# A change to a kernel

A Trainium2 kernel in raw Bass. Each change is traced through the code before it is run; then its result is given, and at the end why.

## The inputs

From the reference program:

~~~python
kernel_name = 'mk_sandwich_d1_jaxref_r8_d73b58'
~~~

The reference program's inputs, by name, type and shape:

~~~text
L0_attn_x: float32 [8, 1024, 128]
L0_attn_ln_w: float32 [2, 128]
L0_attn_ln_b: float32 [2, 128]
L0_attn_W_in: float32 [2, 128, 512]
L0_attn_b_in: float32 [2, 512]
L0_attn_conv_w: float32 [2, 256, 4]
L0_attn_conv_b: float32 [2, 256]
L0_attn_W_xproj: float32 [2, 256, 96]
L0_attn_W_dt: float32 [2, 64, 256]
L0_attn_b_dt: float32 [2, 256]
L0_attn_A_log: float32 [2, 256, 16]
L0_attn_D: float32 [2, 256]
L0_attn_W_out: float32 [2, 256, 128]
L0_attn_b_out: float32 [2, 128]
L0_attn_Wg: float32 [256, 128]
L0_attn_bg: float32 [128]
L0_attn_Wv: float32 [256, 128]
L0_attn_bv: float32 [128]
L0_ffn_router_w: float32 [128, 8]
L0_ffn_w1: float32 [8, 128, 512]
L0_ffn_b1: float32 [8, 512]
L0_ffn_w2: float32 [8, 512, 128]
L0_ffn_b2: float32 [8, 128]
L0_ffn_gamma: float32 [8, 128]
L0_ffn_beta: float32 [8, 128]
~~~

## The kernel

This version passes the check below. Parts that the changes do not touch are left out, as marked.

~~~python
from contextlib import ExitStack
import concourse.bass as bass
from concourse import mybir
F32 = mybir.dt.float32
F32R = mybir.dt.float32r
U32 = mybir.dt.uint32
ALU = mybir.AluOpType
ACT = mybir.ActivationFunctionType
P = 128
ROWS, STEPS, DM = 8, 1024, 128
DI, NS, RANK, TAPS = 256, 16, 64, 4
NH = DI // P
CH = 512
NCH = STEPS // CH
UNITS = 2 * NCH
CPG = P // NS
GPH = P // CPG
GROUPS = NH * GPH
SLOTS = UNITS * GROUPS
TILES = STEPS // P
PAD = TAPS - 1
HRING, XRING, DRING = 8, 8, 3
LAG = 4
EPS_IN, EPS_OUT = 1e-5, 1e-6
NE, FF = 8, 512
FT = FF // P
TC = 512
NTC = ROWS * STEPS // TC
TT = TC // P
class Signal:
    def __init__(self, ctx, nc, name, per):
        self.sem, self.per = ctx.enter_context(nc.semaphore(name)), per
    def at(self, row, count):
        value = row * self.per + count
        return max(value, 0) if isinstance(value, int) else value
def unit_of(u):
    return (0, u) if u < NCH else (1, 2 * NCH - 1 - u)
def group_of(g):
    half, j = divmod(g, GPH)
    tile, r = j % 4, j // 4
    jj = 4 * tile + r
    return half, jj, jj % 8, 2 * half + jj // 8, tile, r
def decay_buffer(s):
    if s >= DRING:
        return s % DRING, s - DRING
    return s, max(e for e in range(-DRING - 1, 0) if (SLOTS + e) % DRING == s)
AHEAD = [0] * 12 + [1, 2, 3, 4, 5, 5, 4, 3, 2, 1] + [0] * 10
def inputs_made(s):
    return range(s + 1 + AHEAD[(s - 1) % GROUPS], s + 2 + AHEAD[s % GROUPS])
def directed(ap, direction):
    return ap if direction == 0 else ap[:, ::-1]
def build(nc, x, ln_w, ln_b, W_in, b_in, conv_w, conv_b, W_xproj, W_dt, b_dt, A_log, Dp, W_out,
          b_out, Wg, bg, Wv, bv, router_w, w1, b1, w2, b2, gamma, beta, out):
    ctx = ExitStack()
    with ctx:
        x3_dram = nc.dram_tensor("x3_scratch", (ROWS * STEPS, DM), F32, kind="Internal").ap()
        ident = ctx.enter_context(nc.sbuf_tensor("ident", [P, P], F32))
        cols = ctx.enter_context(nc.sbuf_tensor("cols", [P, 124], F32))
        mhalf = ctx.enter_context(nc.sbuf_tensor("mhalf", [P, 8], F32))
# ... lines 60 to 64 left out
STACK_DMAS = 4 * 16
LOADS = 21 * 16
PREP_DVE = 39
C_LNW, C_LNB, C_BIN, C_CONVB, C_BDT, C_D, C_BOUT, C_BG, C_BV, C_B1, C_A = \
    0, 2, 4, 12, 16, 20, 24, 26, 27, 28, 60
def mamba(nc, ctx, ident, cols, mhalf, x, ln_w, ln_b, W_in, b_in, conv_w, conv_b, W_xproj, W_dt,
          b_dt, A_log, Dp, W_out, b_out, Wg, bg, Wv, bv, b1, x3_dram):
    def sb(name, shape, dt=F32):
        return ctx.enter_context(nc.sbuf_tensor(name, shape, dt))
    def pb(name, shape):
        return ctx.enter_context(nc.psum_tensor(name, shape, F32))
    def sig(name, per):
        return Signal(ctx, nc, name, per)
# ... lines 78 to 133 left out
    D = pb("D", [P, DRING, CH])
    U = pb("U", [P, 2, CH])
    Y = pb("Y", [P, CH])
    W = pb("W", [P, NH, CH])
# ... lines 138 to 144 left out
    sp_ticks, pool_ticks, dve_ticks = (sig(n, 0) for n in ("sp_ticks", "pool_ticks", "dve_ticks"))
# ... lines 146 to 213 left out
    def dram_row(view, b):
        return view[b] if isinstance(b, int) else view[bass.ds(b, 1), :, :, :].rearrange("o p t d -> (o p) t d")
# ... lines 216 to 218 left out
        def load(dst, src):
            sp.dma_start(dst, src).then_inc(loaded.sem, 16)
            load.n += 16
        load.n = 0
        for at, t in ((C_LNW, ln_w), (C_LNB, ln_b), (C_BIN, b_in), (C_CONVB, conv_b), (C_BDT, b_dt),
                      (C_D, Dp), (C_BOUT, b_out), (C_B1, b1)):
# ... lines 225 to 263 left out
        def load_residual(b):
            sp.dma_start(x3[:, :, :], dram_row(x_rows, b)).then_inc(xres_loaded.sem, 16)
# ... lines 266 to 336 left out
        def softplus_residue(b, u, half):
            pool.wait_ge(exp_ready.sem, exp_ready.at(b, u + 1))
            pool.wait_ge(back_ready.sem, back_ready.at(b, u + 1))
            nc.gpsimd.tensor_tensor(w1p[:, half, :], ex[:, half, :], w1p[:, half, :], ALU.subtract) \
                .then_inc(resid_ready.sem, 1)
# ... lines 342 to 347 left out
        def low_u(b, u, half):
            pool.wait_ge(uhi_ready.sem, uhi_ready.at(b, NH * u + half + 1))
            pool.wait_ge(ustack_loaded[half].sem, ustack_loaded[half].at(b, STACK_DMAS * u))
            nc.gpsimd.tensor_tensor(ulo[:, half, :], u2[:, half, :], uhi[:, half, :].bitcast(F32), ALU.subtract) \
                .then_inc(ulo_ready.sem, 1)
# ... lines 353 to 444 left out
        def evacuate_x2(b):
            act.wait_ge(x2_turned.sem, x2_turned.at(b, 1))
            act.wait_ge(z_mm.sem, z_mm.at(b, 0))
            nc.scalar.activation(x2T[:, PAD:PAD + STEPS], W[:, :, :].rearrange("p a t -> p (a t)"),
                                 ACT.Copy).then_inc(x2T_ready.sem, 1)
        def conv(b, u, half):
            d, _ = unit_of(u)
            act.wait_ge(xp_mm.sem, xp_mm.at(b, NH * u + half + 1))
            nc.scalar.activation(W[:, half, :], W[:, half, :], ACT.Identity,
                                 bias=cbias[:, 2 * d + half:2 * d + half + 1]).then_inc(conv_ready.sem, 1)
# ... lines 455 to 466 left out
        def tanh_z(b, u):
            act.wait_ge(z_ready.sem, z_ready.at(b, NH * (u + 1)))
            act.wait_ge(xp_ready.sem, xp_ready.at(b, NH * (u + 1)))
            nc.scalar.activation(th[:, :, :], W[:, :, :], ACT.Tanh, scale=0.5).then_inc(thz_ready.sem, 1)
        def take_dt(b, u):
            act.wait_ge(dt_mm.sem, dt_mm.at(b, u + 1))
            act.wait_ge(dp_mm.sem, dp_mm.at(b, NH * u))
            nc.scalar.activation(dtT[:, :], W[0:RANK, 0, :], ACT.Copy).then_inc(dt_ready.sem, 1)
        def take_b(b, u):
            act.wait_ge(b_mm.sem, b_mm.at(b, u + 1))
            act.wait_ge(dbx_ready.sem, dbx_ready.at(b, GROUPS * (u - 1)))
            nc.scalar.activation(Brep[:, u % 2, :], W[:, 0, :], ACT.Copy).then_inc(b_ready.sem, 1)
        def take_c(b, u):
            act.wait_ge(c_mm.sem, c_mm.at(b, u + 1))
            act.wait_ge(hc_ready.sem, hc_ready.at(b, GROUPS // 2 * (u - 1)))
            nc.scalar.activation(Crep[:, u % 2, :], W[:, 0, :], ACT.Copy).then_inc(c_ready.sem, 1)
# ... lines 483 to 490 left out
        def softplus_exp(b, u):
            act.wait_ge(abs_ready.sem, abs_ready.at(b, NH * (u + 1)))
            nc.scalar.activation(ex[:, :, :], ex[:, :, :], ACT.Exp, scale=-1.0).then_inc(exp_ready.sem, 1)
        def softplus_one(b, u):
            act.wait_ge(exp_ready.sem, exp_ready.at(b, u + 1))
            act.wait_ge(delta_ready.sem, delta_ready.at(b, NH * u))
            nc.scalar.activation(w1p[:, :, :], ex[:, :, :], ACT.Identity, bias=ones[:, 0:1]).then_inc(onep_ready.sem, 1)
        def softplus_back(b, u):
            act.wait_ge(onep_ready.sem, onep_ready.at(b, u + 1))
            nc.scalar.activation(w1p[:, :, :], w1p[:, :, :], ACT.Identity, bias=ones[:, 1:2]).then_inc(back_ready.sem, 1)
        def softplus_ln(b, u):
            act.wait_ge(u_ready.sem, u_ready.at(b, NH * u))
            act.wait_ge(dlo_ready.sem, dlo_ready.at(b, NH * u))
            nc.scalar.activation(lg[:, :, :], ex[:, :, :], ACT.Ln, bias=ones[:, 0:1]).then_inc(ln_ready.sem, 1)
        def split_delta(b, u, half):
            act.wait_ge(delta_ready.sem, delta_ready.at(b, NH * u + half + 1))
            act.wait_ge(dstack_loaded[half].sem, dstack_loaded[half].at(b, STACK_DMAS * u))
            nc.scalar.activation(dhi[:, half, :], lg[:, half, :], ACT.Copy).then_inc(dhi_ready.sem, 1)
        def split_u(b, u, half):
            act.wait_ge(u_ready.sem, u_ready.at(b, NH * u + half + 1))
            act.wait_ge(ustack_loaded[half].sem, ustack_loaded[half].at(b, STACK_DMAS * u))
            nc.scalar.activation(uhi[:, half, :], u2[:, half, :], ACT.Copy).then_inc(uhi_ready.sem, 1)
# ... lines 513 to 630 left out
    def _(dve):
        prep = made["prep_dve"].sem
        count = [0]
        def step(instruction):
            instruction.then_inc(prep, 1)
            count[0] += 1
            dve.wait_ge(prep, count[0])
# ... lines 638 to 690 left out
        def fix_edge(b, u, half):
            d, _ = unit_of(u)
            dve.wait_ge(conv_ready.sem, conv_ready.at(b, NH * u + half + 1))
            at = W[:, half, 0:3] if d == 0 else W[:, half, CH - 3:CH]
            nc.vector.tensor_tensor(at, at, edge[:, d, :, half], ALU.add).then_inc(edge_done.sem, 1)
# ... lines 696 to 707 left out
        def softplus_sum(b, u):
            dve.wait_ge(ln_ready.sem, ln_ready.at(b, u + 1))
            dve.wait_ge(relu_ready.sem, relu_ready.at(b, NH * (u + 1)))
            nc.vector.tensor_tensor(lg[:, :, :], lg[:, :, :], rl[:, :, :], ALU.add).then_inc(sp_sum.sem, 1)
# ... lines 712 to 754 left out
        def gated_sum(b, c):
            V = W[:, 1, :]
# ... lines 757 to 860 left out
        def turn(src, signal):
            for t in range(TILES):
                last = nc.tensor.transpose(W[:, t // 4, P * (t % 4):P * (t % 4) + P], src[:, t, :], ident[:, :])
            last.then_inc(signal.sem, 1)
        def turn_x2(b):
            pe.wait_ge(sz_ready.sem, sz_ready.at(b, 0))
            pe.wait_ge(x2_ready.sem, x2_ready.at(b, TILES))
            turn(tok, x2_turned)
# ... lines 869 to 919 left out
        def product_delta(b, u, half):
            d, _ = unit_of(u)
            pe.wait_ge(dt_ready.sem, dt_ready.at(b, u + 1))
            nc.tensor.matmul(W[:, half, :], Wdt[:, d, P * half:P * half + P], dtT[:, :],
                             start=True, stop=True).then_inc(dp_mm.sem, 1)
# ... lines 925 to 975 left out
        def turn_sum(b):
            pe.wait_ge(a4_ready.sem, a4_ready.at(b, NCH))
            turn(a4[:, :].rearrange("p (t d) -> p t d", d=DM), a4_turned)
# ... lines 979 to 1066 left out
def experts(nc, ctx, ident, cols, mhalf, router_w, w1, w2, b2, gamma, beta, x3_dram, out):
    def sb(name, shape, dt=F32):
        return ctx.enter_context(nc.sbuf_tensor(name, shape, dt))
    def sig(name, per):
        return Signal(ctx, nc, name, per)
    W1 = sb("W1", [P, NE, FF])
    W2 = sb("W2", [P, NE, FT, DM])
    w2mean = sb("w2mean", [P, NE, FT])
    gam = sb("gam", [P, NE, DM])
    router = sb("router", [P, NE])
    betad = sb("betad", [TT * NE, TT, DM])
    b2row = sb("b2row", [1, NE, DM])
    b2mean = sb("b2mean", [1, NE])
    ones1 = sb("ones1", [1, P])
    iota_i = sb("iota_i", [P, TT, NE], mybir.dt.int32)
    iota = sb("iota", [P, TT, NE])
    x3 = sb("x3c", [P, 2, TT, DM])
    xln = sb("xln", [P, 2, TT, DM])
    xlnT = sb("xlnT", [P, 2, TC])
    st = sb("st", [P, TT, 6])
    mv = sb("mv", [P, TT, 2])
    rs = sb("rs", [P, 2, TT])
# ... lines 1089 to 1095 left out
    gates = sb("gates", [P, 2, TT, NE])
    gT = sb("gT", [TT * NE, P])
    acc = sb("acc", [P, 2, TT, DM])
    hT = sb("hT", [P, 4, TC])
    sq = sb("sq", [P, 2, TT, DM])
    ssq = sb("ssq", [P, 2, TT])
    es = sb("es", [P, 2, 3, TT])
    wexp = sb("wexp", [P, 2, TT, DM])
# ... lines 1104 to 1106 left out
    Hb = ctx.enter_context(nc.psum_tensor("Hb", [P, 4, TC], F32))
    Ob = ctx.enter_context(nc.psum_tensor("Ob", [P, 2, TT, DM], F32))
    Ta = ctx.enter_context(nc.psum_tensor("Ta", [P, TC], F32))
    Tb = ctx.enter_context(nc.psum_tensor("Tb", [P, TC], F32))
    SMALL = (2 + TT) * 16
    JT = NE * FT
    sp_ticks, pool_ticks, dve_ticks = (sig(n, 0) for n in ("sp_ticks2", "pool_ticks2", "dve_ticks2"))
    small_loaded = sig("small_loaded", 0)
    w1_loaded = [sig(f"w1_{e}_loaded", 0) for e in range(NE)]
# ... lines 1116 to 1118 left out
    w2_centred = sig("w2_centred", 0)
    b2_step = sig("b2_step", 0)
    beta_zero = sig("beta_zero", 0)
    const2 = sig("const2", 0)
# ... lines 1123 to 1125 left out
    xln_ready = sig("xln_ready", TT)
    xln_turned = sig("xln_turned", 1)
    xlnT_ready = sig("xlnT_ready", 1)
    logits_mm = sig("logits_mm", 1)
    logits_ready = sig("logits_ready", 1)
    top_ready = sig("top_ready", TT)
    topi_ready = sig("topi_ready", TT)
# ... lines 1133 to 1141 left out
    acc_ready = sig("acc_ready", 1)
    h_mm = sig("h_mm", JT)
    gelu_ready = sig("gelu_ready", JT)
    o_mm = sig("o_mm", JT)
    res_ready = sig("res_ready", NE)
    ssq_ready = sig("ssq_ready", NE * TT)
    evar_ready = sig("evar_ready", NE)
    erstd_ready = sig("erstd_ready", NE)
    escale_ready = sig("escale_ready", NE)
    wexp_ready = sig("wexp_ready", NE * TT)
    acc_added = sig("acc_added", NE)
# ... lines 1153 to 1159 left out
    def at(view, c):
        return view[c] if isinstance(c, int) else view[bass.ds(c, 1), :, :, :].rearrange("o p t d -> (o p) t d")
    def chunks(eng, prepare, body):
        prepare(0, 0)
        body(0, 0, True, False)
        body(1, 1, True, True)
        with eng.Fori(1, NTC // 2 - 1) as pair:
            body(pair * 2, 0, True, True)
            body(pair * 2 + 1, 1, True, True)
        body(NTC - 2, 0, True, True)
        body(NTC - 1, 1, False, True)
    block = ctx.enter_context(nc.Block())
    @block.sync
    def _(sp):
        sp.dma_start(x3[:, 0], x3_v[0]).then_inc(x3c_loaded[0].sem, 16)
        sp.dma_start(router[:, :], router_w).then_inc(small_loaded.sem, 16)
        sp.dma_start(b2row[:, :, :], b2.rearrange("(o e) d -> o e d", o=1)).then_inc(b2_loaded.sem, 16)
        sp.dma_start(W1[:, 0, :], w1[0]).then_inc(w1_loaded[0].sem, 16)
        sp.dma_start(W2[:, 0], w2[0].rearrange("(f p) d -> p f d", p=P)).then_inc(w2_loaded[0].sem, 16)
        sp.dma_start(gam[:, :, :].rearrange("p e d -> p (e d)"),
                     gamma.rearrange("(o e) d -> o (e d)", o=1).to_broadcast([P, NE * DM])) \
            .then_inc(small_loaded.sem, 16)
        sp.wait_ge(beta_zero.sem, 1)
        for t in range(TT):
            sp.dma_start(betad[NE * t:NE * t + NE, t, :], beta).then_inc(small_loaded.sem, 16)
        for e in range(1, NE):
            sp.dma_start(W1[:, e, :], w1[e]).then_inc(w1_loaded[e].sem, 16)
            sp.dma_start(W2[:, e], w2[e].rearrange("(f p) d -> p f d", p=P)).then_inc(w2_loaded[e].sem, 16)
        def load_x3(c, p):
            sp.wait_ge(final_ready.sem, final_ready.at(c, -1))
            sp.sem_inc(sp_ticks.sem, 1)
            sp.dma_start(x3[:, p], at(x3_v, c)).then_inc(x3c_loaded[p].sem, 16)
        def store(c, p):
            sp.wait_ge(final_ready.sem, final_ready.at(c, 1))
            sp.sem_inc(sp_ticks.sem, 1)
            sp.dma_start(at(out_v, c), acc[:, p]).then_inc(stored[p].sem, 16)
        def body(c, p, has_next, has_last):
            if has_next:
                load_x3(c + 1, 1 - p)
            if has_last:
                store(c - 1, 1 - p)
        chunks(nc.sync, lambda c, p: None, body)
        store(NTC - 1, 1)
        for p in range(2):
            sp.wait_ge(stored[p].sem, stored[p].at(NTC, 0))
    @block.gpsimd
    def _(pool):
        nc.gpsimd.memset(betad[:, :, :], 0.0).then_inc(beta_zero.sem, 1)
        nc.gpsimd.memset(ones1[:, :], 1.0).then_inc(const2.sem, 1)
        nc.gpsimd.iota(iota_i[:, :, :], pattern=[[0, TT], [1, NE]], base=0, channel_multiplier=0) \
            .then_inc(const2.sem, 1)
        def rstd(var, ve, r, scale, eps, done, c):
            nc.gpsimd.tensor_scalar(ve, var, scale, eps, ALU.mult, ALU.add).then_inc(done.sem, 1)
            pool.wait_ge(done.sem, done.at(c, 1))
            nc.gpsimd.tensor_tensor(r, ve, mhalf[:, 0:TT], ALU.pow).then_inc(done.sem, 1)
        def prepare(c, p):
            pool.wait_ge(stats_done.sem, stats_done.at(c, 2 * TT))
            pool.sem_inc(pool_ticks.sem, 1)
            rstd(mv[:, :, 1], rs[:, 0, :], rs[:, 1, :], 1.0, EPS_IN, rstd_done, c)
        def body(c, p, has_next, has_last):
            for e in range(NE):
                q = e % 2
                pool.wait_ge(ssq_ready.sem, ssq_ready.at(c, TT * (e + 1)))
                pool.sem_inc(pool_ticks.sem, 1)
                nc.gpsimd.tensor_scalar(es[:, q, 0, :], ssq[:, q, :], 1.0 / DM, EPS_OUT, ALU.mult, ALU.add) \
                    .then_inc(evar_ready.sem, 1)
                pool.wait_ge(evar_ready.sem, evar_ready.at(c, e + 1))
                pool.wait_ge(escale_ready.sem, escale_ready.at(c, e - 1))
                nc.gpsimd.tensor_tensor(es[:, q, 1, :], es[:, q, 0, :], mhalf[:, 0:TT], ALU.pow) \
                    .then_inc(erstd_ready.sem, 1)
                pool.wait_ge(wexp_ready.sem, wexp_ready.at(c, TT * (e + 1)))
                if e == 0:
                    pool.wait_ge(acc_ready.sem, acc_ready.at(c, 1))
                pool.wait_ge(acc_added.sem, acc_added.at(c, e))
                nc.gpsimd.tensor_tensor(acc[:, p], acc[:, p], wexp[:, q], ALU.add).then_inc(acc_added.sem, 1)
                if e == 0 and has_last:
                    pool.wait_ge(stats2_done.sem, stats2_done.at(c - 1, 2 * TT))
                    pool.sem_inc(pool_ticks.sem, 1)
                    rstd(mv2[:, :, 1], rs2[:, 0, :], rs2[:, 1, :], 1.0, EPS_IN, rstd2_done, c - 1)
                if e == 2 and has_next:
                    prepare(c + 1, 1 - p)
        chunks(nc.gpsimd, prepare, body)
        pool.wait_ge(stats2_done.sem, stats2_done.at(NTC - 1, 2 * TT))
        rstd(mv2[:, :, 1], rs2[:, 0, :], rs2[:, 1, :], 1.0, EPS_IN, rstd2_done, NTC - 1)
    @block.scalar
    def _(act):
        def take_xlnT(c, p):
            act.wait_ge(xln_turned.sem, xln_turned.at(c, 1))
            act.wait_ge(h_mm.sem, h_mm.at(c, -JT))
            nc.scalar.activation(xlnT[:, p, :], Ta[:, :], ACT.Copy).then_inc(xlnT_ready.sem, 1)
        def gate_tanh(c, p):
            act.wait_ge(gap_ready.sem, gap_ready.at(c, 1))
            nc.scalar.activation(gap[:, :], gap[:, :], ACT.Tanh, scale=0.5).then_inc(gtanh_ready.sem, 1)
        def take_gT(c, p):
            act.wait_ge(gates_turned.sem, gates_turned.at(c, 1))
            act.wait_ge(beta_mm.sem, beta_mm.at(c, 0))
            nc.scalar.activation(gT[:, :], Tb[0:TT * NE, 128:256], ACT.Copy).then_inc(gT_ready.sem, 1)
        def take_beta(c, p):
            act.wait_ge(beta_mm.sem, beta_mm.at(c, 1))
            act.wait_ge(stored[p].sem, stored[p].at(c, -8 * p))
            nc.scalar.activation(acc[:, p].rearrange("p t d -> p (t d)"), Ta[:, :], ACT.Copy) \
                .then_inc(acc_ready.sem, 1)
        def prepare(c, p):
            take_xlnT(c, p)
            gate_tanh(c, p)
            take_gT(c, p)
            take_beta(c, p)
        def gelu(c, t):
            act.wait_ge(h_mm.sem, h_mm.at(c, t + 1))
            act.wait_ge(o_mm.sem, o_mm.at(c, t + 1 - 4))
            e, f = divmod(t, FT)
            at = C_B1 + FT * e + f
            nc.scalar.activation(hT[:, t % 4, :], Hb[:, t % 4, :], ACT.Gelu, bias=cols[:, at:at + 1]) \
                .then_inc(gelu_ready.sem, 1)
        def squares(c, e):
            q = e % 2
            act.wait_ge(res_ready.sem, res_ready.at(c, e + 1))
            act.wait_ge(evar_ready.sem, evar_ready.at(c, e - 1))
            act.wait_ge(ssq_ready.sem, ssq_ready.at(c, TT * (e - 1)))
            for i in range(TT):
                nc.scalar.activation(sq[:, q, i, :], Ob[:, q, i, :], ACT.Square, accum_out=ssq[:, q, i:i + 1]) \
                    .then_inc(ssq_ready.sem, 1)
        def body(c, p, has_next, has_last):
            for t in range(JT):
                e, f = divmod(t, FT)
                gelu(c, t)
                if f == 2 and e > 0:
                    squares(c, e - 1)
                if has_next:
                    if t == 18:
                        take_xlnT(c + 1, 1 - p)
                    if t == 26:
                        gate_tanh(c + 1, 1 - p)
                    if t == 29:
                        take_gT(c + 1, 1 - p)
                    if t == 31:
                        take_beta(c + 1, 1 - p)
            squares(c, NE - 1)
        chunks(nc.scalar, prepare, body)
    @block.vector
    def _(dve):
        dve.wait_ge(const2.sem, 2)
        nc.vector.tensor_copy(iota[:, :, :], iota_i[:, :, :]).then_inc(b2_step.sem, 1)
        dve.wait_ge(b2_loaded.sem, 16)
        nc.vector.reduce_sum(b2mean[:, :], b2row[:, :, :], axis=mybir.AxisListType.X).then_inc(b2_step.sem, 1)
        dve.wait_ge(b2_step.sem, 2)
        nc.vector.tensor_scalar(b2mean[:, :], b2mean[:, :], 1.0 / DM, None, ALU.mult).then_inc(b2_step.sem, 1)
        dve.wait_ge(b2_step.sem, 3)
        nc.vector.tensor_tensor(b2row[:, :, :], b2row[:, :, :],
                                b2mean[:, :].rearrange("p (e o) -> p e o", o=1).to_broadcast([1, NE, DM]),
                                ALU.subtract).then_inc(b2_step.sem, 1)
        def centre(e):
            dve.wait_ge(w2_loaded[e].sem, 16)
            m = w2mean[:, e, :]
            nc.vector.reduce_sum(m, W2[:, e], axis=mybir.AxisListType.X).then_inc(w2_summed.sem, 1)
            dve.wait_ge(w2_summed.sem, 2 * e + 1)
            nc.vector.tensor_scalar(m, m, 1.0 / DM, None, ALU.mult).then_inc(w2_summed.sem, 1)
            dve.wait_ge(w2_summed.sem, 2 * e + 2)
            nc.vector.tensor_tensor(W2[:, e], W2[:, e],
                                    m.rearrange("p (f o) -> p f o", o=1).to_broadcast([P, FT, DM]),
                                    ALU.subtract).then_inc(w2_centred.sem, 1)
        def norm(c, p):
            dve.wait_ge(x3c_loaded[p].sem, x3c_loaded[p].at(c, 16 - 8 * p))
            dve.wait_ge(rstd_done.sem, rstd_done.at(c, 0))
            dve.wait_ge(xln_ready.sem, xln_ready.at(c, 0))
            for t in range(TT):
                nc.vector.bn_stats(st[:, t, :], x3[:, p, t, :]).then_inc(stats_done.sem, 1)
            dve.wait_ge(stats_done.sem, stats_done.at(c, TT))
            dve.sem_inc(dve_ticks.sem, 1)
            for t in range(TT):
                nc.vector.bn_aggr(mv[:, t, :], st[:, t, :]).then_inc(stats_done.sem, 1)
        def make_xln(c, p):
            dve.wait_ge(rstd_done.sem, rstd_done.at(c, 2))
            dve.wait_ge(stats_done.sem, stats_done.at(c, 2 * TT))
            dve.wait_ge(res_ready.sem, res_ready.at(c, -NE))
            for t in range(TT):
                nc.vector.tensor_scalar(xln[:, p, t, :], x3[:, p, t, :], mv[:, t, 0:1], rs[:, 1, t:t + 1],
                                        ALU.subtract, ALU.mult).then_inc(xln_ready.sem, 1)
        def top2(c, p):
            dve.wait_ge(logits_mm.sem, logits_mm.at(c, 1))
            dve.wait_ge(topi_ready.sem, topi_ready.at(c, 0))
            nc.vector.tensor_copy(logits[:, :, :].rearrange("p t e -> p (t e)"), Tb[:, 0:TT * NE]) \
                .then_inc(logits_ready.sem, 1)
            dve.wait_ge(logits_ready.sem, logits_ready.at(c, 1))
            dve.sem_inc(dve_ticks.sem, 1)
            for t in range(TT):
                nc.vector.max(top[:, t, :], logits[:, t, :]).then_inc(top_ready.sem, 1)
            dve.wait_ge(top_ready.sem, top_ready.at(c, TT))
            dve.sem_inc(dve_ticks.sem, 1)
            for t in range(TT):
                nc.vector.max_index(topi[:, t, :], top[:, t, :], logits[:, t, :]).then_inc(topi_ready.sem, 1)
            dve.wait_ge(gw_ready.sem, gw_ready.at(c, 0))
            nc.vector.tensor_tensor(gap[:, :], top[:, :, 0], top[:, :, 1], ALU.subtract).then_inc(gap_ready.sem, 1)
            dve.wait_ge(topi_ready.sem, topi_ready.at(c, TT))
            dve.wait_ge(gates_ready.sem, gates_ready.at(c, 0))
            nc.vector.tensor_copy(topf[:, :, :], topi[:, :, 0:2]).then_inc(topf_ready.sem, 1)
            dve.wait_ge(topf_ready.sem, topf_ready.at(c, 1))
            for k in range(2):
                nc.vector.tensor_tensor(pick[:, k], iota[:, :, :],
                                        topf[:, :, k:k + 1].to_broadcast([P, TT, NE]), ALU.is_equal) \
                    .then_inc(pick_step.sem, 1)
        def make_gates(c, p):
            dve.wait_ge(gtanh_ready.sem, gtanh_ready.at(c, 1))
            nc.vector.tensor_scalar(gw[:, 0, :], gap[:, :], 0.5, 0.5, ALU.mult, ALU.add).then_inc(gw_ready.sem, 1)
            nc.vector.tensor_scalar(gw[:, 1, :], gap[:, :], -0.5, 0.5, ALU.mult, ALU.add).then_inc(gw_ready.sem, 1)
            dve.wait_ge(gw_ready.sem, gw_ready.at(c, 2))
            dve.wait_ge(pick_step.sem, pick_step.at(c, 2))
            for k in range(2):
                nc.vector.tensor_tensor(pick[:, k], pick[:, k],
                                        gw[:, k, :].rearrange("p (t o) -> p t o", o=1).to_broadcast([P, TT, NE]),
                                        ALU.mult).then_inc(pick_step.sem, 1)
            dve.wait_ge(pick_step.sem, pick_step.at(c, 4))
            dve.wait_ge(escale_ready.sem, escale_ready.at(c, -NE))
            dve.wait_ge(gates_turned.sem, gates_turned.at(c, -1))
            nc.vector.tensor_tensor(gates[:, p], pick[:, 0], pick[:, 1], ALU.add).then_inc(gates_ready.sem, 1)
        def add_residual(c, e, p):
            q = e % 2
            dve.wait_ge(o_mm.sem, o_mm.at(c, FT * (e + 1)))
            nc.vector.tensor_tensor(Ob[:, q], Ob[:, q], xln[:, p], ALU.add).then_inc(res_ready.sem, 1)
        def scale(c, e, p):
            q = e % 2
            dve.wait_ge(erstd_ready.sem, erstd_ready.at(c, e + 1))
            if e == 0:
                dve.wait_ge(gates_ready.sem, gates_ready.at(c, 1))
            nc.vector.tensor_tensor(es[:, q, 2, :], es[:, q, 1, :], gates[:, p, :, e], ALU.mult) \
                .then_inc(escale_ready.sem, 1)
            dve.wait_ge(escale_ready.sem, escale_ready.at(c, e + 1))
            dve.wait_ge(acc_added.sem, acc_added.at(c, e - 1))
            for t in range(TT):
                nc.vector.scalar_tensor_tensor(wexp[:, q, t, :], Ob[:, q, t, :], es[:, q, 2, t:t + 1],
                                               gam[:, e, :], ALU.mult, ALU.mult).then_inc(wexp_ready.sem, 1)
        def stats_last(c, p):
            dve.wait_ge(acc_added.sem, acc_added.at(c, NE))
            dve.wait_ge(rstd2_done.sem, rstd2_done.at(c, 0))
            dve.wait_ge(y_ready.sem, y_ready.at(c, 0))
            for t in range(TT):
                nc.vector.bn_stats(st2[:, t, :], acc[:, p, t, :]).then_inc(stats2_done.sem, 1)
            dve.wait_ge(stats2_done.sem, stats2_done.at(c, TT))
            dve.sem_inc(dve_ticks.sem, 1)
            for t in range(TT):
                nc.vector.bn_aggr(mv2[:, t, :], st2[:, t, :]).then_inc(stats2_done.sem, 1)
        def finish(c, p):
            dve.wait_ge(rstd2_done.sem, rstd2_done.at(c, 2))
            dve.wait_ge(stats2_done.sem, stats2_done.at(c, 2 * TT))
            for t in range(TT):
                nc.vector.tensor_scalar(acc[:, p, t, :], acc[:, p, t, :], mv2[:, t, 0:1], rs2[:, 1, t:t + 1],
                                        ALU.subtract, ALU.mult).then_inc(y_ready.sem, 1)
            dve.wait_ge(y_ready.sem, y_ready.at(c, TT))
            nc.vector.tensor_tensor(acc[:, p], acc[:, p], x3[:, p], ALU.add).then_inc(final_ready.sem, 1)
        def prepare(c, p):
            norm(c, p)
            make_xln(c, p)
            centre(0)
            top2(c, p)
            make_gates(c, p)
        def body(c, p, has_next, has_last):
            for e in range(NE):
                if isinstance(c, int) and c == 0 and e < NE - 1:
                    if e == 0:
                        centre(1)
                    if e + 2 < NE:
                        centre(e + 2)
                add_residual(c, e, p)
                if e > 0:
                    scale(c, e - 1, p)
                if e == 0 and has_last:
                    scale(c - 1, NE - 1, 1 - p)
                    stats_last(c - 1, 1 - p)
                if e == 1 and has_last:
                    finish(c - 1, 1 - p)
                if has_next:
                    if e == 2:
                        norm(c + 1, 1 - p)
                    if e == 3:
                        make_xln(c + 1, 1 - p)
                    if e == 5:
                        top2(c + 1, 1 - p)
                    if e == 6:
                        make_gates(c + 1, 1 - p)
        chunks(nc.vector, prepare, body)
        scale(NTC - 1, NE - 1, 1)
        stats_last(NTC - 1, 1)
        finish(NTC - 1, 1)
    @block.tensor
    def _(pe):
        def turn_xln(c, p):
            pe.wait_ge(xln_ready.sem, xln_ready.at(c, TT))
            pe.wait_ge(acc_ready.sem, acc_ready.at(c, 0))
            for t in range(TT):
                last = nc.tensor.transpose(Ta[:, P * t:P * t + P], xln[:, p, t, :], ident[:, :])
            last.then_inc(xln_turned.sem, 1)
        def route(c, p):
            pe.wait_ge(xlnT_ready.sem, xlnT_ready.at(c, 1))
            pe.wait_ge(gT_ready.sem, gT_ready.at(c, 0))
            for t in range(TT):
                last = nc.tensor.matmul(Tb[:, NE * t:NE * t + NE], xlnT[:, p, P * t:P * t + P], router[:, :],
                                        start=True, stop=True)
            last.then_inc(logits_mm.sem, 1)
        def turn_gates(c, p):
            pe.wait_ge(gates_ready.sem, gates_ready.at(c, 1))
            nc.tensor.transpose(Tb[0:TT * NE, 128:256], gates[:, p].rearrange("p t e -> p (t e)"), ident[:, :]) \
                .then_inc(gates_turned.sem, 1)
        def add_beta(c, p):
            pe.wait_ge(gT_ready.sem, gT_ready.at(c, 1))
            nc.tensor.matmul(Ta[:, :], gT[:, :], betad[:, :, :].rearrange("k t d -> k (t d)"),
                             start=True, stop=True).then_inc(beta_mm.sem, 1)
        def prepare(c, p):
            turn_xln(c, p)
            pe.wait_ge(small_loaded.sem, SMALL)
            route(c, p)
            turn_gates(c, p)
            add_beta(c, p)
        def hidden(c, t, p):
            e, f = divmod(t, FT)
            if isinstance(c, int) and c == 0 and f == 0:
                pe.wait_ge(w1_loaded[e].sem, 16)
            if t == 0:
                pe.wait_ge(xlnT_ready.sem, xlnT_ready.at(c, 1))
            pe.wait_ge(gelu_ready.sem, gelu_ready.at(c, t + 1 - 4))
            nc.tensor.matmul(Hb[:, t % 4, :], W1[:, e, P * f:P * f + P], xlnT[:, p, :], start=True, stop=True) \
                .then_inc(h_mm.sem, 1)
        def outputs(c, t, p):
            e, f = divmod(t, FT)
            q = e % 2
            if f == 0:
                if isinstance(c, int) and c == 0:
                    pe.wait_ge(w2_centred.sem, e + 1)
                    pe.wait_ge(b2_step.sem, 4)
                pe.wait_ge(wexp_ready.sem, wexp_ready.at(c, TT * (e - 1)))
                nc.tensor.matmul(Ob[:, q].rearrange("p t d -> p (t d)"), ones1[:, :],
                                 b2row[:, e:e + 1, :].to_broadcast([1, TT, DM]), start=True, stop=False,
                                 skip_group_check=True)
            pe.wait_ge(gelu_ready.sem, gelu_ready.at(c, t + 1))
            for i in range(TT):
                last = nc.tensor.matmul(Ob[:, q, i, :], hT[:, t % 4, P * i:P * i + P], W2[:, e, f, :],
                                        start=False, stop=(f == FT - 1), skip_group_check=True)
            last.then_inc(o_mm.sem, 1)
        def body(c, p, has_next, has_last):
            hidden(c, 0, p)
            hidden(c, 1, p)
            for t in range(JT):
                if t + 2 < JT:
                    hidden(c, t + 2, p)
                outputs(c, t, p)
                if has_next:
                    if t == 17:
                        turn_xln(c + 1, 1 - p)
                    if t == 20:
                        route(c + 1, 1 - p)
                    if t == 28:
                        turn_gates(c + 1, 1 - p)
                    if t == 30:
                        add_beta(c + 1, 1 - p)
        chunks(nc.tensor, prepare, body)
_INS = ['L0_attn_x', 'L0_attn_ln_w', 'L0_attn_ln_b', 'L0_attn_W_in', 'L0_attn_b_in', 'L0_attn_conv_w',
        'L0_attn_conv_b', 'L0_attn_W_xproj', 'L0_attn_W_dt', 'L0_attn_b_dt', 'L0_attn_A_log', 'L0_attn_D',
# ... lines 1516 to 1518 left out
def kernel(**inputs):
# ... lines 1520 to 1524 left out
    for name in _INS:
        a = np.ascontiguousarray(inputs[name])
        arrays[f"in_{name}"] = a
        args.append(nc.dram_tensor(f"in_{name}", a.shape, mybir.dt.from_np(a.dtype), kind="ExternalInput").ap())
    out = nc.dram_tensor("out_0", (ROWS, STEPS, DM), F32, kind="ExternalOutput").ap()
# ... lines 1530 to 1533 left out
~~~

## The check

Each version is built for the chip and then run in the instruction-level simulator with its race detector on. The run must end, and the outputs must be finite and agree with the reference within bounds. A version can fail by a data race, a semaphore race, a deadlock, NaN or inf, wrong values, a read of memory that it has not written, or a refusal by the build. The simulator fills memory that was never written with NaN and refuses most reads of bytes that still belong to an earlier tile.

## Change 1, to the kernel above

~~~diff
--- before.py
+++ after.py
@@ -1069,20 +1069,31 @@
         return ctx.enter_context(nc.sbuf_tensor(name, shape, dt))
     def sig(name, per):
         return Signal(ctx, nc, name, per)
+    HB = 4
+    LEAD = 3
     W1 = sb("W1", [P, NE, FF])
     W2 = sb("W2", [P, NE, FT, DM])
+    W1hi = sb("W1hi", [P, NE, FF], F32R)
+    W1lo = sb("W1lo", [P, NE, FF], F32R)
+    W2hi = sb("W2hi", [P, NE, FT, DM], F32R)
+    W2lo = sb("W2lo", [P, NE, FT, DM], F32R)
+    b2hi = sb("b2hi", [1, NE, DM], F32R)
+    b2lo = sb("b2lo", [1, NE, DM], F32R)
     w2mean = sb("w2mean", [P, NE, FT])
     gam = sb("gam", [P, NE, DM])
     router = sb("router", [P, NE])
     betad = sb("betad", [TT * NE, TT, DM])
     b2row = sb("b2row", [1, NE, DM])
     b2mean = sb("b2mean", [1, NE])
-    ones1 = sb("ones1", [1, P])
+    ones_f = sb("ones_f", [1, P])
+    ones1 = sb("ones1", [1, P], F32R)
     iota_i = sb("iota_i", [P, TT, NE], mybir.dt.int32)
     iota = sb("iota", [P, TT, NE])
     x3 = sb("x3c", [P, 2, TT, DM])
     xln = sb("xln", [P, 2, TT, DM])
-    xlnT = sb("xlnT", [P, 2, TC])
+    xlnT = sb("xlnT", [P, TC])
+    xhi = sb("xhi", [P, 2, TC], F32R)
+    xlo = sb("xlo", [P, 2, TC], F32R)
     st = sb("st", [P, TT, 6])
     mv = sb("mv", [P, TT, 2])
     rs = sb("rs", [P, 2, TT])
@@ -1096,7 +1107,9 @@
     gates = sb("gates", [P, 2, TT, NE])
     gT = sb("gT", [TT * NE, P])
     acc = sb("acc", [P, 2, TT, DM])
-    hT = sb("hT", [P, 4, TC])
+    hT = sb("hT", [P, HB, TC])
+    hhi = sb("hhi", [P, HB, TC], F32R)
+    hlo = sb("hlo", [P, HB, TC], F32R)
     sq = sb("sq", [P, 2, TT, DM])
     ssq = sb("ssq", [P, 2, TT])
     es = sb("es", [P, 2, 3, TT])
@@ -1126,6 +1139,14 @@
     xln_ready = sig("xln_ready", TT)
     xln_turned = sig("xln_turned", 1)
     xlnT_ready = sig("xlnT_ready", 1)
+    xhi_ready = sig("xhi_ready", 1)
+    xlo_ready = sig("xlo_ready", 1)
+    w1hi_ready = sig("w1hi_ready", 0)
+    w1lo_ready = sig("w1lo_ready", 0)
+    w2hi_ready = sig("w2hi_ready", 0)
+    w2lo_ready = sig("w2lo_ready", 0)
+    hhi_ready = [sig(f"hhi{k}_ready", JT // 2) for k in range(2)]
+    hlo_ready = sig("hlo_ready", JT)
     logits_mm = sig("logits_mm", 1)
     logits_ready = sig("logits_ready", 1)
     top_ready = sig("top_ready", TT)
@@ -1205,7 +1226,7 @@
     @block.gpsimd
     def _(pool):
         nc.gpsimd.memset(betad[:, :, :], 0.0).then_inc(beta_zero.sem, 1)
-        nc.gpsimd.memset(ones1[:, :], 1.0).then_inc(const2.sem, 1)
+        nc.gpsimd.memset(ones_f[:, :], 1.0).then_inc(const2.sem, 1)
         nc.gpsimd.iota(iota_i[:, :, :], pattern=[[0, TT], [1, NE]], base=0, channel_multiplier=0) \
             .then_inc(const2.sem, 1)
         def rstd(var, ve, r, scale, eps, done, c):
@@ -1216,37 +1237,60 @@
             pool.wait_ge(stats_done.sem, stats_done.at(c, 2 * TT))
             pool.sem_inc(pool_ticks.sem, 1)
             rstd(mv[:, :, 1], rs[:, 0, :], rs[:, 1, :], 1.0, EPS_IN, rstd_done, c)
+        def high(c, t):
+            pool.wait_ge(gelu_ready.sem, gelu_ready.at(c, t + 1))
+            pool.sem_inc(pool_ticks.sem, 1)
+            pool.wait_ge(o_mm.sem, o_mm.at(c, t + 1 - HB))
+            pool.sem_inc(pool_ticks.sem, 1)
+            nc.gpsimd.tensor_copy(hhi[:, t % HB, :], hT[:, t % HB, :]).then_inc(hhi_ready[0].sem, 1)
+        def rstd_expert(c, e):
+            q = e % 2
+            pool.wait_ge(ssq_ready.sem, ssq_ready.at(c, TT * (e + 1)))
+            pool.sem_inc(pool_ticks.sem, 1)
+            nc.gpsimd.tensor_scalar(es[:, q, 0, :], ssq[:, q, :], 1.0 / DM, EPS_OUT, ALU.mult, ALU.add) \
+                .then_inc(evar_ready.sem, 1)
+            pool.wait_ge(evar_ready.sem, evar_ready.at(c, e + 1))
+            pool.wait_ge(escale_ready.sem, escale_ready.at(c, e - 1))
+            nc.gpsimd.tensor_tensor(es[:, q, 1, :], es[:, q, 0, :], mhalf[:, 0:TT], ALU.pow) \
+                .then_inc(erstd_ready.sem, 1)
+        def accumulate(c, e, p):
+            pool.wait_ge(wexp_ready.sem, wexp_ready.at(c, TT * (e + 1)))
+            if e == 0:
+                pool.wait_ge(acc_ready.sem, acc_ready.at(c, 1))
+            pool.wait_ge(acc_added.sem, acc_added.at(c, e))
+            nc.gpsimd.tensor_tensor(acc[:, p], acc[:, p], wexp[:, e % 2], ALU.add).then_inc(acc_added.sem, 1)
         def body(c, p, has_next, has_last):
-            for e in range(NE):
-                q = e % 2
-                pool.wait_ge(ssq_ready.sem, ssq_ready.at(c, TT * (e + 1)))
-                pool.sem_inc(pool_ticks.sem, 1)
-                nc.gpsimd.tensor_scalar(es[:, q, 0, :], ssq[:, q, :], 1.0 / DM, EPS_OUT, ALU.mult, ALU.add) \
-                    .then_inc(evar_ready.sem, 1)
-                pool.wait_ge(evar_ready.sem, evar_ready.at(c, e + 1))
-                pool.wait_ge(escale_ready.sem, escale_ready.at(c, e - 1))
-                nc.gpsimd.tensor_tensor(es[:, q, 1, :], es[:, q, 0, :], mhalf[:, 0:TT], ALU.pow) \
-                    .then_inc(erstd_ready.sem, 1)
-                pool.wait_ge(wexp_ready.sem, wexp_ready.at(c, TT * (e + 1)))
-                if e == 0:
-                    pool.wait_ge(acc_ready.sem, acc_ready.at(c, 1))
-                pool.wait_ge(acc_added.sem, acc_added.at(c, e))
-                nc.gpsimd.tensor_tensor(acc[:, p], acc[:, p], wexp[:, q], ALU.add).then_inc(acc_added.sem, 1)
-                if e == 0 and has_last:
+            for t in range(0, JT, 2):
+                high(c, t)
+                if t % FT == 0 and t >= 8:
+                    rstd_expert(c, (t - 8) // FT)
+                elif t in (0, 4) and has_last:
+                    rstd_expert(c - 1, NE - 2 + t // FT)
+                if t % FT == 2 and t >= 10:
+                    accumulate(c, (t - 10) // FT, p)
+                elif t in (2, 6) and has_last:
+                    accumulate(c - 1, NE - 2 + t // FT, 1 - p)
+                if t == 10 and has_last:
                     pool.wait_ge(stats2_done.sem, stats2_done.at(c - 1, 2 * TT))
                     pool.sem_inc(pool_ticks.sem, 1)
                     rstd(mv2[:, :, 1], rs2[:, 0, :], rs2[:, 1, :], 1.0, EPS_IN, rstd2_done, c - 1)
-                if e == 2 and has_next:
+                if t == 18 and has_next:
                     prepare(c + 1, 1 - p)
         chunks(nc.gpsimd, prepare, body)
+        for e in (NE - 2, NE - 1):
+            rstd_expert(NTC - 1, e)
+            accumulate(NTC - 1, e, 1)
         pool.wait_ge(stats2_done.sem, stats2_done.at(NTC - 1, 2 * TT))
         rstd(mv2[:, :, 1], rs2[:, 0, :], rs2[:, 1, :], 1.0, EPS_IN, rstd2_done, NTC - 1)
     @block.scalar
     def _(act):
         def take_xlnT(c, p):
             act.wait_ge(xln_turned.sem, xln_turned.at(c, 1))
+            act.wait_ge(logits_mm.sem, logits_mm.at(c, 0))
+            act.wait_ge(xlo_ready.sem, xlo_ready.at(c, 0))
+            nc.scalar.activation(xlnT[:, :], Ta[:, :], ACT.Copy).then_inc(xlnT_ready.sem, 1)
             act.wait_ge(h_mm.sem, h_mm.at(c, -JT))
-            nc.scalar.activation(xlnT[:, p, :], Ta[:, :], ACT.Copy).then_inc(xlnT_ready.sem, 1)
+            nc.scalar.activation(xhi[:, p, :], Ta[:, :], ACT.Copy).then_inc(xhi_ready.sem, 1)
         def gate_tanh(c, p):
             act.wait_ge(gap_ready.sem, gap_ready.at(c, 1))
             nc.scalar.activation(gap[:, :], gap[:, :], ACT.Tanh, scale=0.5).then_inc(gtanh_ready.sem, 1)
@@ -1262,15 +1306,17 @@
         def prepare(c, p):
             take_xlnT(c, p)
             gate_tanh(c, p)
-            take_gT(c, p)
-            take_beta(c, p)
         def gelu(c, t):
             act.wait_ge(h_mm.sem, h_mm.at(c, t + 1))
-            act.wait_ge(o_mm.sem, o_mm.at(c, t + 1 - 4))
+            act.wait_ge(hlo_ready.sem, hlo_ready.at(c, t + 1 - HB))
             e, f = divmod(t, FT)
-            at = C_B1 + FT * e + f
-            nc.scalar.activation(hT[:, t % 4, :], Hb[:, t % 4, :], ACT.Gelu, bias=cols[:, at:at + 1]) \
+            bias = cols[:, C_B1 + FT * e + f:C_B1 + FT * e + f + 1]
+            nc.scalar.activation(hT[:, t % HB, :], Hb[:, t % HB, :], ACT.Gelu, bias=bias) \
                 .then_inc(gelu_ready.sem, 1)
+            if t % 2:
+                act.wait_ge(o_mm.sem, o_mm.at(c, t + 1 - HB))
+                nc.scalar.activation(hhi[:, t % HB, :], Hb[:, t % HB, :], ACT.Gelu, bias=bias) \
+                    .then_inc(hhi_ready[1].sem, 1)
         def squares(c, e):
             q = e % 2
             act.wait_ge(res_ready.sem, res_ready.at(c, e + 1))
@@ -1281,21 +1327,28 @@
                     .then_inc(ssq_ready.sem, 1)
         def body(c, p, has_next, has_last):
             for t in range(JT):
-                e, f = divmod(t, FT)
                 gelu(c, t)
-                if f == 2 and e > 0:
-                    squares(c, e - 1)
-                if has_next:
-                    if t == 18:
-                        take_xlnT(c + 1, 1 - p)
-                    if t == 26:
-                        gate_tanh(c + 1, 1 - p)
-                    if t == 29:
-                        take_gT(c + 1, 1 - p)
-                    if t == 31:
-                        take_beta(c + 1, 1 - p)
-            squares(c, NE - 1)
+                if t % FT == 3 and t >= 7:
+                    squares(c, (t - 7) // FT)
+                elif t == 3 and has_last:
+                    squares(c - 1, NE - 1)
+                if t == 0:
+                    take_gT(c, p)
+                if t == 6:
+                    take_beta(c, p)
+                if t == 24 and has_next:
+                    take_xlnT(c + 1, 1 - p)
+                if t == 29 and has_next:
+                    gate_tanh(c + 1, 1 - p)
+        def high_weights(e):
+            act.wait_ge(w1_loaded[e].sem, 16)
+            nc.scalar.activation(W1hi[:, e, :], W1[:, e, :], ACT.Copy).then_inc(w1hi_ready.sem, 1)
+            act.wait_ge(w2_centred.sem, e + 1)
+            nc.scalar.activation(W2hi[:, e], W2[:, e], ACT.Copy).then_inc(w2hi_ready.sem, 1)
+        for e in range(NE):
+            high_weights(e)
         chunks(nc.scalar, prepare, body)
+        squares(NTC - 1, NE - 1)
     @block.vector
     def _(dve):
         dve.wait_ge(const2.sem, 2)
@@ -1308,6 +1361,20 @@
         nc.vector.tensor_tensor(b2row[:, :, :], b2row[:, :, :],
                                 b2mean[:, :].rearrange("p (e o) -> p e o", o=1).to_broadcast([1, NE, DM]),
                                 ALU.subtract).then_inc(b2_step.sem, 1)
+        dve.wait_ge(const2.sem, 2)
+        nc.vector.tensor_copy(ones1[:, :], ones_f[:, :]).then_inc(b2_step.sem, 1)
+        dve.wait_ge(b2_step.sem, 5)
+        nc.vector.tensor_copy(b2hi[:, :, :], b2row[:, :, :]).then_inc(b2_step.sem, 1)
+        dve.wait_ge(b2_step.sem, 6)
+        nc.vector.tensor_tensor(b2lo[:, :, :], b2row[:, :, :], b2hi[:, :, :].bitcast(F32), ALU.subtract) \
+            .then_inc(b2_step.sem, 1)
+        def low_weights(e):
+            dve.wait_ge(w1hi_ready.sem, e + 1)
+            nc.vector.tensor_tensor(W1lo[:, e, :], W1[:, e, :], W1hi[:, e, :].bitcast(F32), ALU.subtract) \
+                .then_inc(w1lo_ready.sem, 1)
+            dve.wait_ge(w2hi_ready.sem, e + 1)
+            nc.vector.tensor_tensor(W2lo[:, e], W2[:, e], W2hi[:, e].bitcast(F32), ALU.subtract) \
+                .then_inc(w2lo_ready.sem, 1)
         def centre(e):
             dve.wait_ge(w2_loaded[e].sem, 16)
             m = w2mean[:, e, :]
@@ -1335,6 +1402,17 @@
             for t in range(TT):
                 nc.vector.tensor_scalar(xln[:, p, t, :], x3[:, p, t, :], mv[:, t, 0:1], rs[:, 1, t:t + 1],
                                         ALU.subtract, ALU.mult).then_inc(xln_ready.sem, 1)
+        def low_x(c, p):
+            dve.wait_ge(xhi_ready.sem, xhi_ready.at(c, 1))
+            dve.wait_ge(h_mm.sem, h_mm.at(c, -JT))
+            nc.vector.tensor_tensor(xlo[:, p, :], Ta[:, :], xhi[:, p, :].bitcast(F32), ALU.subtract) \
+                .then_inc(xlo_ready.sem, 1)
+        def low(c, t):
+            dve.wait_ge(hhi_ready[t % 2].sem, hhi_ready[t % 2].at(c, t // 2 + 1))
+            dve.wait_ge(gelu_ready.sem, gelu_ready.at(c, t + 1))
+            dve.wait_ge(o_mm.sem, o_mm.at(c, t + 1 - HB))
+            nc.vector.tensor_tensor(hlo[:, t % HB, :], hT[:, t % HB, :], hhi[:, t % HB, :].bitcast(F32),
+                                    ALU.subtract).then_inc(hlo_ready.sem, 1)
         def top2(c, p):
             dve.wait_ge(logits_mm.sem, logits_mm.at(c, 1))
             dve.wait_ge(topi_ready.sem, topi_ready.at(c, 0))
@@ -1409,34 +1487,42 @@
         def prepare(c, p):
             norm(c, p)
             make_xln(c, p)
-            centre(0)
+            low_x(c, p)
             top2(c, p)
             make_gates(c, p)
         def body(c, p, has_next, has_last):
-            for e in range(NE):
-                if isinstance(c, int) and c == 0 and e < NE - 1:
-                    if e == 0:
-                        centre(1)
-                    if e + 2 < NE:
-                        centre(e + 2)
-                add_residual(c, e, p)
-                if e > 0:
-                    scale(c, e - 1, p)
-                if e == 0 and has_last:
-                    scale(c - 1, NE - 1, 1 - p)
-                    stats_last(c - 1, 1 - p)
-                if e == 1 and has_last:
-                    finish(c - 1, 1 - p)
+            for t in range(JT):
+                low(c, t)
+                if t % FT == 2 and t >= 6:
+                    add_residual(c, (t - 6) // FT, p)
+                elif t == 2 and has_last:
+                    add_residual(c - 1, NE - 1, 1 - p)
+                if t % FT == 1 and t >= 9:
+                    scale(c, (t - 9) // FT, p)
+                elif t in (1, 5) and has_last:
+                    scale(c - 1, NE - 2 + t // FT, 1 - p)
+                if has_last:
+                    if t == 8:
+                        stats_last(c - 1, 1 - p)
+                    if t == 12:
+                        finish(c - 1, 1 - p)
                 if has_next:
-                    if e == 2:
+                    if t == 16:
                         norm(c + 1, 1 - p)
-                    if e == 3:
+                    if t == 20:
                         make_xln(c + 1, 1 - p)
-                    if e == 5:
+                    if t == 24:
+                        low_x(c + 1, 1 - p)
+                    if t == 26:
                         top2(c + 1, 1 - p)
-                    if e == 6:
+                    if t == 30:
                         make_gates(c + 1, 1 - p)
+        for e in range(NE):
+            centre(e)
+            low_weights(e)
         chunks(nc.vector, prepare, body)
+        scale(NTC - 1, NE - 2, 1)
+        add_residual(NTC - 1, NE - 1, 1)
         scale(NTC - 1, NE - 1, 1)
         stats_last(NTC - 1, 1)
         finish(NTC - 1, 1)
@@ -1452,7 +1538,7 @@
             pe.wait_ge(xlnT_ready.sem, xlnT_ready.at(c, 1))
             pe.wait_ge(gT_ready.sem, gT_ready.at(c, 0))
             for t in range(TT):
-                last = nc.tensor.matmul(Tb[:, NE * t:NE * t + NE], xlnT[:, p, P * t:P * t + P], router[:, :],
+                last = nc.tensor.matmul(Tb[:, NE * t:NE * t + NE], xlnT[:, P * t:P * t + P], router[:, :],
                                         start=True, stop=True)
             last.then_inc(logits_mm.sem, 1)
         def turn_gates(c, p):
@@ -1467,49 +1553,59 @@
             turn_xln(c, p)
             pe.wait_ge(small_loaded.sem, SMALL)
             route(c, p)
+            for t in range(LEAD):
+                hidden(c, t, p)
             turn_gates(c, p)
-            add_beta(c, p)
         def hidden(c, t, p):
             e, f = divmod(t, FT)
             if isinstance(c, int) and c == 0 and f == 0:
-                pe.wait_ge(w1_loaded[e].sem, 16)
+                pe.wait_ge(w1hi_ready.sem, e + 1)
+                pe.wait_ge(w1lo_ready.sem, e + 1)
             if t == 0:
-                pe.wait_ge(xlnT_ready.sem, xlnT_ready.at(c, 1))
-            pe.wait_ge(gelu_ready.sem, gelu_ready.at(c, t + 1 - 4))
-            nc.tensor.matmul(Hb[:, t % 4, :], W1[:, e, P * f:P * f + P], xlnT[:, p, :], start=True, stop=True) \
-                .then_inc(h_mm.sem, 1)
+                pe.wait_ge(xlo_ready.sem, xlo_ready.at(c, 1))
+                pe.wait_ge(xhi_ready.sem, xhi_ready.at(c, 1))
+            pe.wait_ge(gelu_ready.sem, gelu_ready.at(c, t + 1 - HB))
+            if t % 2:
+                pe.wait_ge(hhi_ready[1].sem, hhi_ready[1].at(c, (t - HB) // 2 + 1))
+            for k, (w, xx) in enumerate(((W1hi, xhi), (W1hi, xlo), (W1lo, xhi))):
+                last = nc.tensor.matmul(Hb[:, t % HB, :], w[:, e, P * f:P * f + P], xx[:, p, :],
+                                        start=(k == 0), stop=(k == 2))
+            last.then_inc(h_mm.sem, 1)
         def outputs(c, t, p):
             e, f = divmod(t, FT)
             q = e % 2
             if f == 0:
                 if isinstance(c, int) and c == 0:
-                    pe.wait_ge(w2_centred.sem, e + 1)
-                    pe.wait_ge(b2_step.sem, 4)
+                    pe.wait_ge(w2hi_ready.sem, e + 1)
+                    pe.wait_ge(w2lo_ready.sem, e + 1)
+                    pe.wait_ge(b2_step.sem, 7)
                 pe.wait_ge(wexp_ready.sem, wexp_ready.at(c, TT * (e - 1)))
-                nc.tensor.matmul(Ob[:, q].rearrange("p t d -> p (t d)"), ones1[:, :],
-                                 b2row[:, e:e + 1, :].to_broadcast([1, TT, DM]), start=True, stop=False,
-                                 skip_group_check=True)
-            pe.wait_ge(gelu_ready.sem, gelu_ready.at(c, t + 1))
+                for k, b2part in enumerate((b2hi, b2lo)):
+                    nc.tensor.matmul(Ob[:, q].rearrange("p t d -> p (t d)"), ones1[:, :],
+                                     b2part[:, e:e + 1, :].to_broadcast([1, TT, DM]), start=(k == 0), stop=False,
+                                     skip_group_check=True)
+            pe.wait_ge(hlo_ready.sem, hlo_ready.at(c, t + 1))
             for i in range(TT):
-                last = nc.tensor.matmul(Ob[:, q, i, :], hT[:, t % 4, P * i:P * i + P], W2[:, e, f, :],
-                                        start=False, stop=(f == FT - 1), skip_group_check=True)
+                for k, (h, w) in enumerate(((hhi, W2hi), (hhi, W2lo), (hlo, W2hi))):
+                    last = nc.tensor.matmul(Ob[:, q, i, :], h[:, t % HB, P * i:P * i + P], w[:, e, f, :],
+                                            start=False, stop=(f == FT - 1 and k == 2), skip_group_check=True)
             last.then_inc(o_mm.sem, 1)
         def body(c, p, has_next, has_last):
-            hidden(c, 0, p)
-            hidden(c, 1, p)
             for t in range(JT):
-                if t + 2 < JT:
-                    hidden(c, t + 2, p)
+                if t + LEAD < JT:
+                    hidden(c, t + LEAD, p)
+                elif has_next:
+                    hidden(c + 1, t + LEAD - JT, 1 - p)
                 outputs(c, t, p)
+                if t == 1:
+                    add_beta(c, p)
                 if has_next:
-                    if t == 17:
+                    if t == 20:
                         turn_xln(c + 1, 1 - p)
-                    if t == 20:
+                    if t == 23:
                         route(c + 1, 1 - p)
-                    if t == 28:
+                    if t == 29:
                         turn_gates(c + 1, 1 - p)
-                    if t == 30:
-                        add_beta(c + 1, 1 - p)
         chunks(nc.tensor, prepare, body)
 _INS = ['L0_attn_x', 'L0_attn_ln_w', 'L0_attn_ln_b', 'L0_attn_W_in', 'L0_attn_b_in', 'L0_attn_conv_w',
         'L0_attn_conv_b', 'L0_attn_W_xproj', 'L0_attn_W_dt', 'L0_attn_b_dt', 'L0_attn_A_log', 'L0_attn_D',
~~~

### Trace

1. Hunks in order.
 - Declarations: adds HB=4, LEAD=3, F32R hi/lo copies of W1, W2, b2, x and h, plus `ones_f`; `xlnT` becomes a single slot; nine new semaphores.
 - Pool: memset moves to `ones_f`; `high` copies even tiles to `hhi`; `rstd_expert` and `accumulate` are re-slotted by t, with tails for experts 6 and 7.
 - ScalarE: `xhi` is taken from Ta; odd `hhi` comes from a second Gelu; squares, gT and beta move; `high_weights` runs first.
 - VectorE: b2/ones split, `low_weights`, `low_x`, `low`, and a new body schedule.
 - TensorE: three-term matmuls, `hidden` led by 3 across chunks, and moved turn/route/beta.

2. Space. Growth per partition: weights 4×16 KiB, b2 parts 8 KiB, xhi/xlo 8 less 2 KiB, hhi/hlo 16 KiB, ones_f 0.5 KiB; about 94.5 KiB. The printed large buffers before were about 75 KiB (W1 and W2 32, hT 8, x3, xln, acc, sq, wexp, xlnT, gam and b2row 4 each, betad 2, and small ones). About 170 KiB against roughly 208 KiB usable leaves room. Mamba's banks D 3, U 2, Y 1, W 2 fill PSUM, and Hb 4, Ob 2, Ta, Tb fill it again, so the passing kernel must release mamba's memory before the experts; the releasing lines are left out.

3. Who writes the new constants? VectorE's `b2_step` goes 1 iota, 2 sum, 3 scale, 4 subtract, 5 `ones1`, 6 `b2hi`, 7 `b2lo`. `b2hi` waits 5, `b2lo` waits 6, and PE waits 7. `ones_f` is covered by `const2` ≥ 2.

4. Could the weight preparation cycle? VectorE does `centre(e)`, then waits `w1hi_ready`. ScalarE does W1hi(e), waits `w2_centred` e+1, then W2hi(e). Centre precedes the wait, so each e completes. W1lo's read of the DMA-loaded W1 is ordered through ScalarE's `w1_loaded` wait. PE waits hi and lo counts for every e of chunk 0.

5. Prepare, chunk 0. PE: turn, route, hidden 0..2, turn_gates. Hidden 0 needs xlo; VectorE's `low_x` stands before `top2` and needs only xhi from `take_xlnT`. `top2` needs logits, from route ahead of hidden. `make_gates` needs `gate_tanh`, in ScalarE's prepare. `take_gT` at ScalarE t=0 and `add_beta` at PE t=1 follow turn_gates. No cycle.

6. Ring of four. Gelu(t) waits `hlo_ready` t-3, and `low` has waited for `hhi`, so both readers of hT are done. `hhi` writers wait o_mm t-3; outputs waited for hlo, so low's read of hhi is covered as well. `hlo` waits o_mm too. Hb: odd hidden waits `(t - HB) // 2 + 1`: t=1 gives -1, hence 16c-1, the 15 odd tiles through 29 of the previous chunk; t=3 gives 0 (tile 31); t=5 gives 1. Those are the exact prior occupants. Even tiles are read only by the first Gelu, so no PE/ScalarE bank collision occurs.

7. Does the expert pipeline deadlock in the middle? outputs(8) waits wexp 4, from scale(0) after low(9). Low(9) needs hidden(9), issued at PE t=6, and o_mm 6. Scale(0) needs Pool's rstd(0) at t=8, needing squares(0) at ScalarE t=7, needing add_residual(0) at VectorE t=6 with o_mm 4. All precede outputs(8). At 24, scale(4) follows low(25), whose hidden was issued at PE t=22. At 28, scale(5) follows low(29), hidden at PE t=26.

8. Next-chunk chain. norm is at VectorE t=16 and Pool prepare at 18, after accumulate(2), whose scale is at VectorE t=17. make_xln is at 20, turn_xln at PE 20. Route at PE 23 waits `take_xlnT` after ScalarE gelu(24); hidden(24) was issued at PE 21 and hlo 21 is available, so it proceeds. `top2` at VectorE 26 follows route. turn_gates at PE 29 waits make_gates at VectorE 30, after low(30): hidden(30) went out at PE 27, o_mm 27 is met, and add_residual(6) needs o_mm 28, also earlier. gate_tanh at ScalarE 29 needs hidden(29), PE 26. hidden(c+1,0), at PE 29, needs low_x from VectorE 24. It closes.

9. Chunk boundary. outputs(c,0) waits wexp at 32c-4, which is expert 6 of c-1, from scale at t=1 after low(c,1); hidden(c,1) was issued at PE t=30 of c-1. outputs(c,4) waits expert 7, scaled at VectorE t=5 after low(5), hidden at PE t=2. Its rstd is Pool t=4, squares ScalarE t=3, residual VectorE t=2. Accumulate 7 is Pool t=6, stats_last VectorE 8, rstd2 Pool 10, finish VectorE 12; load_x3(c+1) waits that finish and norm at 16 follows.

10. Is Ta safe with a new VectorE reader? `low_x` waits `xhi_ready`, after both ScalarE reads, whose queue the Trainium skill's PSUM page calls strict FIFO. The next writer, add_beta(c), follows hidden(c,0), which waited `xlo_ready`. turn_xln(c+1) waits `acc_ready`. The same skill forbids two engines in one bank and quadrant at once; the waits keep them apart. Tb: route waits gT_ready of c, and turn_gates follows gates_ready, after top2's read.

11. Slots of x: xhi/xlo wait h_mm at 32(c-1), the end of chunk c-2, the prior user. The single xlnT waits logits_mm c. xln's rewrite waits res_ready through c-2's expert 7. acc, gates and wexp keep adequate counts under the new order: scale(e) waits acc_added e-1, so expert e-2's wexp slot is free.

12. Legality and values. `low_x` has one PSUM and one SBUF input; Pool copies only SBUF. K=1 bias matmuls: b2hi with start, b2lo accumulating over the whole Ob bank. Hi·hi + hi·lo + lo·hi drops only lo·lo. How Pool's copy rounds to F32R the Trainium skill does not say; the residual is taken from the value actually stored, which limits the damage.

13. Tails: VectorE scale 6, residual 7, scale 7; ScalarE squares 7; Pool rstd/accumulate 6 then 7. scale(6) needs squares(6) at ScalarE t=31. The counts end. Each new semaphore has one incrementing engine; hhi is split by parity for that purpose.

14. Weighing: no fault was found. The riskiest new access is VectorE's read of Ta, closed by `pe.wait_ge(xlo_ready.sem, xlo_ready.at(c, 1))` ahead of add_beta. Residual doubt lies in F32R rounding on Pool and in unseen allocations. The forecast is a pass.

Verdict before the run: it passes the check (chance of passing: 84 in 100).

### Result

The version passed the check.

## Why change 1 passed

A near version deadlocked:

~~~text
DeadlockException: Deadlock detected!
simulate(): machine quiescent with 40 timeline(s) still parked — deadlock:
  core 0 I-11280: parked on SemWait { wait: SyncWait { sync_type: semaphore, id: 250, ant_name: Some("final_ready"), wait_mode: sem_ge_imm, wait_value: Some(1), wait_reg: None }, receive_overhead_ns: 0 }
  core 0 I-11503: parked on SemWait { wait: SyncWait { sync_type: semaphore, id: 238, ant_name: Some("gelu_ready"), wait_mode: sem_ge_imm, wait_value: Some(37), wait_reg: None }, receive_overhead_ns: 8 }
[cut]
~~~

From that version to this one:

~~~diff
--- before.py
+++ after.py
@@ -1265,10 +1265,10 @@
                 if t % FT == 0 and t >= 8:
                     rstd_expert(c, (t - 8) // FT)
-                elif t == 4 and has_last:
-                    rstd_expert(c - 1, NE - 1)
+                elif t in (0, 4) and has_last:
+                    rstd_expert(c - 1, NE - 2 + t // FT)
                 if t % FT == 2 and t >= 10:
                     accumulate(c, (t - 10) // FT, p)
-                elif t == 6 and has_last:
-                    accumulate(c - 1, NE - 1, 1 - p)
+                elif t in (2, 6) and has_last:
+                    accumulate(c - 1, NE - 2 + t // FT, 1 - p)
                 if t == 10 and has_last:
                     pool.wait_ge(stats2_done.sem, stats2_done.at(c - 1, 2 * TT))
@@ -1278,6 +1278,7 @@
                     prepare(c + 1, 1 - p)
         chunks(nc.gpsimd, prepare, body)
-        rstd_expert(NTC - 1, NE - 1)
-        accumulate(NTC - 1, NE - 1, 1)
+        for e in (NE - 2, NE - 1):
+            rstd_expert(NTC - 1, e)
+            accumulate(NTC - 1, e, 1)
         pool.wait_ge(stats2_done.sem, stats2_done.at(NTC - 1, 2 * TT))
         rstd(mv2[:, :, 1], rs2[:, 0, :], rs2[:, 1, :], 1.0, EPS_IN, rstd2_done, NTC - 1)
@@ -1499,6 +1500,6 @@
                 if t % FT == 1 and t >= 9:
                     scale(c, (t - 9) // FT, p)
-                elif t == 5 and has_last:
-                    scale(c - 1, NE - 1, 1 - p)
+                elif t in (1, 5) and has_last:
+                    scale(c - 1, NE - 2 + t // FT, 1 - p)
                 if has_last:
                     if t == 8:
@@ -1521,4 +1522,5 @@
             low_weights(e)
         chunks(nc.vector, prepare, body)
+        scale(NTC - 1, NE - 2, 1)
         add_residual(NTC - 1, NE - 1, 1)
         scale(NTC - 1, NE - 1, 1)
~~~

The easiest place to break is the chunk boundary. Before chunk c's first `Ob` matmul, `wexp_ready.at(c, TT * (e - 1))` with e = 0 asks for 32c - 4, so experts 0 to 6 of the previous chunk must be scaled. For chunk 1 that is 28. The in-chunk schedule `t % FT == 1 and t >= 9` scales experts 0 to 5 only, giving 24. The line `scale(c - 1, NE - 2 + t // FT, 1 - p)` at t = 1 adds expert 6. It follows only `low(c, 1)`, whose `hidden` PE issued at t = 30 of the previous chunk. Pool's `rstd_expert` at t = 0 supplies its rstd.

The near version never took the rstd of expert 6, scaled it or accumulated it. TensorE would stop at 28 after `hidden(1, 3)`, so ScalarE could bring `gelu_ready` only to 36. Pool's `high(1, 4)` asks for 37, the printed wait I-11503, likely that one. It stands before the next `rstd_expert`, and VectorE's `scale` of expert 7 stands behind `low(1, 5)`, so nothing lifts 24. The `final_ready` wait for 1 is likely sync's `load_x3` of chunk 2, a consequence. The rule is the code's own counts; the message agrees. The tail hunks do the same for the last chunk; a version lacking only those was not run.

The trace in hindsight. The forecast was right. Step 9 decided it: it traced the wait for 32c - 4 to expert 6, scaled at t = 1, which the near version left out; step 13 covered the last chunk's tail. Step 14 named the VectorE read of Ta as the riskiest access, and its closing line holds, but the near version's run shows the boundary schedule as the place that broke. Step 2 rested partly on left-out allocations, and step 12 left Pool's rounding to F32R open. The pass settles both for the build and the simulator's bounds; a run on a chip is not run.

To carry over. When a per-chunk loop is re-slotted so that late experts spill into the next chunk, list which expert each slot handles on every engine, and check that each wait's count is reached by work that does not itself stand behind that wait.
